# Layer-3 attention on the slot path: the normalised weights as one exponential of a difference of logs, with the ACT, GpSimd, VectorE and TensorE handshakes reworked

A Trainium2 kernel in raw Bass, reviewed for correctness before it was run.

## The reference

~~~python
import numpy as np
import jax
import jax.numpy as jnp
def _softmax(x, axis=-1):
    return jax.nn.softmax(x, axis=axis)
def _gelu(x):
    return jax.nn.gelu(x, approximate=True)
def _silu(x):
    return jax.nn.silu(x)
def _sigmoid(x):
    return jax.nn.sigmoid(x)
def _layernorm(x, axis=-1, eps=1e-05):
    m = jnp.mean(x, axis=axis, keepdims=True)
    v = jnp.var(x, axis=axis, keepdims=True)
    return (x - m) / jnp.sqrt(v + eps)
def _scatter_add(tgt, idx, src, axis=0):
    return tgt.at[idx].add(src)
def _segment_sum(src, seg, n):
    return jax.ops.segment_sum(src, seg, n)
kernel_name = 'mk_adj_preln_d4_adj_r2_5a9217'
def setup_inputs(seed: int=0):
    np.random.seed(seed)
    _w = jnp.asarray
    def _rec_inputs():
        import jax
        import jax.numpy as jnp
        _gk = jax.random.key(seed)
        x = 0.0002141 + 1 * jax.random.normal(jax.random.fold_in(_gk, 1), (2048, 128), jnp.float32)
        _a = jax.random.bernoulli(jax.random.fold_in(_gk, 2), 0.000976562, (2048, 2048))
        _af = _a.astype(jnp.float32)
        adj = _af
        return (x, adj)
    x, adj = _rec_inputs()
    def _L0_gnn_setup():
        import jax, jax.numpy as jnp
        import numpy as np
        N = 3072
        IN_F = 128
        OUT_F = 128
        H = 4
        OUT_PER_HEAD = OUT_F // H
        ALPHA = 0.2
        NEG_BIG = -9000000000000000.0
        key = jax.random.key(seed)
        k1, k2, k3, k4 = jax.random.split(key, 4)
        h_mat = jax.random.normal(k1, (N, IN_F), dtype=jnp.float32)
        adj = (jax.random.uniform(k2, (N, N)) < 0.05).astype(jnp.float32)
        weight = jax.random.normal(k3, (IN_F, H * OUT_PER_HEAD), dtype=jnp.float32) * (1.0 / np.sqrt(IN_F))
        att_weight = jax.random.normal(k4, (H, 2 * OUT_PER_HEAD), dtype=jnp.float32) * (1.0 / np.sqrt(OUT_PER_HEAD))
        return {'h_mat': h_mat, 'adj': adj, 'weight': weight, 'att_weight': att_weight}
    _L0_gnn_all = _L0_gnn_setup()
    _L0_gnn_in = {k: v for k, v in _L0_gnn_all.items() if k in ('weight', 'att_weight')}
    del _L0_gnn_all
    def _L1_gnn_setup():
        import jax, jax.numpy as jnp
        import numpy as np
        N, E, D = (4096, 4096, 128)
        key = jax.random.key(seed)
        k1, k2 = jax.random.split(key)
        X = jax.random.normal(k1, (N, D), dtype=jnp.float32)
        H = jax.random.uniform(k2, (N, E), dtype=jnp.float32)
        return {'X': X, 'H': H}
    _L1_gnn_all = _L1_gnn_setup()
    _L1_gnn_in = {k: v for k, v in _L1_gnn_all.items() if k in ()}
    del _L1_gnn_all
    def _L2_gnn_setup():
        import jax, jax.numpy as jnp
        import numpy as np
        N, C_IN, C_OUT, K = (4096, 128, 128, 3)
        key = jax.random.key(seed)
        k1, k2, k3 = jax.random.split(key, 3)
        x = jax.random.normal(k1, (N, C_IN), dtype=jnp.float32)
        L = jax.random.normal(k2, (N, N), dtype=jnp.float32) / np.sqrt(N).astype(np.float32)
        W = jax.random.normal(k3, (K, C_OUT, C_IN), dtype=jnp.float32) / np.sqrt(C_IN).astype(np.float32)
        return {'x': x, 'L': L, 'W': W}
    _L2_gnn_all = _L2_gnn_setup()
    _L2_gnn_in = {k: v for k, v in _L2_gnn_all.items() if k in ('W',)}
    del _L2_gnn_all
    def _L3_gnn_setup():
        import jax, jax.numpy as jnp
        import numpy as np
        N_NODE = 2048
        N_FEA_IN = 128
        N_FEA_OUT = 128
        key = jax.random.key(seed)
        k_x, k_a, k_w, k_att = jax.random.split(key, 4)
        stdv_w = 1.0 / np.sqrt(N_FEA_OUT)
        stdv_a = 1.0 / np.sqrt(2 * N_FEA_OUT)
        X = jax.random.normal(k_x, (N_NODE, N_FEA_IN), dtype=jnp.float32)
        A = jax.random.uniform(k_a, (N_NODE, N_NODE), dtype=jnp.float32)
        W = jax.random.uniform(k_w, (N_FEA_IN, N_FEA_OUT), minval=-stdv_w, maxval=stdv_w, dtype=jnp.float32)
        a = jax.random.uniform(k_att, (1, 2 * N_FEA_OUT), minval=-stdv_a, maxval=stdv_a, dtype=jnp.float32)
        return {'X': X, 'A': A, 'W': W, 'a': a}
    _L3_gnn_all = _L3_gnn_setup()
    _L3_gnn_in = {k: v for k, v in _L3_gnn_all.items() if k in ('W', 'a')}
    del _L3_gnn_all
    return {'x': x, 'adj': adj, 'L0_gnn_weight': _L0_gnn_in['weight'], 'L0_gnn_att_weight': _L0_gnn_in['att_weight'], 'L2_gnn_W': _L2_gnn_in['W'], 'L3_gnn_W': _L3_gnn_in['W'], 'L3_gnn_a': _L3_gnn_in['a']}
def reference(x, adj, L0_gnn_weight, L0_gnn_att_weight, L2_gnn_W, L3_gnn_W, L3_gnn_a):
    import jax
    import jax.numpy as jnp
    def _L0_gnn_ref(h_mat, adj, weight, att_weight):
        import jax, jax.numpy as jnp
        import numpy as np
        N = 3072
        IN_F = 128
        OUT_F = 128
        H = 4
        OUT_PER_HEAD = OUT_F // H
        ALPHA = 0.2
        NEG_BIG = -9000000000000000.0
        n = h_mat.shape[0]
        wh = jnp.matmul(h_mat, weight).reshape(n, H, OUT_PER_HEAD)
        a_src = att_weight[:, :OUT_PER_HEAD]
        a_dst = att_weight[:, OUT_PER_HEAD:]
        logit_parent = jnp.einsum('nhf,hf->nh', wh, a_src)
        logit_child = jnp.einsum('nhf,hf->nh', wh, a_dst)
        e = jax.nn.leaky_relu(logit_parent[:, None, :] + logit_child[None, :, :], ALPHA)
        att = jnp.where(adj[..., None] > 0, e, NEG_BIG)
        att = jax.nn.softmax(att, axis=1)
        h_prime = jnp.einsum('njh,jhf->nhf', att, wh)
        return h_prime.reshape(n, -1)
    def _L1_gnn_ref(X, H):
        import jax, jax.numpy as jnp
        import numpy as np
        N, E, D = (4096, 4096, 128)
        msg = jnp.matmul(H.T, X)
        inv_deg = 1.0 / H.sum(axis=0)
        inv_deg = jnp.where(jnp.isinf(inv_deg), 0.0, inv_deg)
        return msg * inv_deg[:, None]
    def _L2_gnn_ref(x, L, W):
        import jax, jax.numpy as jnp
        import numpy as np
        N, C_IN, C_OUT, K = (4096, 128, 128, 3)
        k = W.shape[0]
        T0 = x
        T1 = L @ x
        out = T0 @ W[0].T
        if k > 1:
            out = out + T1 @ W[1].T
        for j in range(2, k):
            T2 = 2.0 * (L @ T1) - T0
            out = out + T2 @ W[j].T
            T0, T1 = (T1, T2)
        return out
    def _L3_gnn_ref(X, A, W, a):
        import jax, jax.numpy as jnp
        import numpy as np
        N_NODE = 2048
        N_FEA_IN = 128
        N_FEA_OUT = 128
        XW = jnp.matmul(X, W)
        f = W.shape[1]
        s_col = jnp.matmul(XW, a[0, :f])
        s_row = jnp.matmul(XW, a[0, f:])
        Z1 = jax.nn.leaky_relu(s_row[:, None] + s_col[None, :], negative_slope=0.01)
        den = jnp.exp(Z1)
        num = jnp.matmul(A, den)
        att = jnp.where(num != 0, den / jnp.where(num != 0, num, 1.0), 0.0)
        H = jnp.matmul(A, jnp.matmul(att, XW))
        return H
    h = jnp.maximum(_layernorm(x, axis=-1), 0.0)
    x = x + _L0_gnn_ref(h, adj, L0_gnn_weight, L0_gnn_att_weight)
    h = jnp.maximum(_layernorm(x, axis=-1), 0.0)
    x = x + _L1_gnn_ref(h, adj)
    h = jnp.maximum(_layernorm(x, axis=-1), 0.0)
    x = x + _L2_gnn_ref(h, adj, L2_gnn_W)
    h = jnp.maximum(_layernorm(x, axis=-1), 0.0)
    x = x + _L3_gnn_ref(h, adj, L3_gnn_W, L3_gnn_a)
    return x
_drawn_inputs = setup_inputs
def setup_inputs(seed=0):
    import zlib
    import numpy as np
    out = dict(_drawn_inputs(seed))
    spreads = {}
    factors = {'L0_gnn_att_weight': 3.122}
    for name, (base, spread) in spreads.items():
        noise = np.random.default_rng([zlib.crc32(name.encode()), seed]).standard_normal(out[name].shape)
        drawn = base * np.exp(spread * noise) if base else spread * noise
        out[name] = jnp.asarray(drawn.astype(out[name].dtype))
    for name, factor in factors.items():
        out[name] = (out[name] * factor).astype(out[name].dtype)
    return out
~~~

## The kernel before

This version passed the check below.

Parts that the change does not touch are left out, as marked.

~~~python
import concourse.bass as bass
from concourse import mybir
from contextlib import ExitStack
F32 = mybir.dt.float32
F32R = mybir.dt.float32r
I32 = mybir.dt.int32
BF16 = mybir.dt.bfloat16
ALU = mybir.AluOpType
ACT = mybir.ActivationFunctionType
AX_X = mybir.AxisListType.X
P = 128
N = 2048
T = N // P
D = 128
H = 4
F = D // H
F1 = F + 1
HALF = N // 2
HT = T // 2
BANK = 512
PW = 3 * D + 2
PC = 3 * D + 1
WC = H * F1 + H
CHUNKS = ((0, 5), (5, 10), (10, 16))
NC = len(CHUNKS)
EPS = 1e-5
TINY = 1.2e-38
KB = 1024
LOW = 1.25
def gnn_stack(nc, x, adj, w0, att0, w2, w3, a3, out):
    ctx = ExitStack()
    with ctx:
        def at(name, kb, shape, dt=F32):
            return nc.alloc_sbuf_tensor_at(name, shape, dt, offset=int((kb + LOW) * KB))
        def sem(name):
            return ctx.enter_context(nc.semaphore(name))
        A = at("A", 0, [P, T, N], BF16)
        ATr = at("ATr", 0, [P, T, HALF], F32R)
        AT = at("AT", 64, [P, T, N], BF16)
        X = at("X", 128, [P, T, D])
        WX = at("WX", 136, [P, T, WC])
        WH = WX[:, :, 0:H * F1].rearrange("p t (h f) -> p t h f", f=F1)
        B = 144.5
# ... lines 44 to 58 left out
        O = at("O", B + 57, [P, T, H, F1])
# ... lines 60 to 62 left out
        G = [at(f"G_{b}", B + 4 * b, [P, T, P], BF16) for b in range(2)]
# ... lines 64 to 91 left out
        XW = at("XW", 204, [P, T, D])
# ... lines 93 to 95 left out
        pcs3 = at("pcs3", 176.5, [P, T, PW], BF16)
        s3 = [at("s3_0", 189, [P, T, D]), at("s3_1", 197, [P, T, D])]
        denc = [at(f"denc_{b}", 24 * b, [P, NC, N]) for b in range(2)]
        dTc = [at(f"dTc_{b}", 48 + 8 * b, [P, T, P]) for b in range(2)]
        G3 = [at(f"G3_{b}", 136 + 4 * b, [P, T, P], BF16) for b in range(2)]
        yc = [[at(f"yc_{b}{c}", 152 + 8 * b + 2 * c, [P, BANK]) for c in range(4)] for b in range(2)]
        E01 = at("E01", 168, [P, N])
        Eb = at("Eb", 176, [P, T, P], BF16)
        ATc3 = [at(f"ATc3_{b}", 196 + 1.5 * b, [P, NC, P]) for b in range(2)]
        tc = [at(f"tc_{b}", 199 + 2 * b, [P, BANK]) for b in range(2)]
        top = [(LOW + 212.5) * KB]
        def const(name, shape, dt=F32):
            size = 1
            for n in shape[1:]:
                size *= n
            size = -(-size * (2 if dt == BF16 else 4) // 32) * 32
            t = nc.alloc_sbuf_tensor_at(name, shape, dt, offset=int(top[0]))
            top[0] += size
            return t
# ... lines 115 to 153 left out
        bank = [ctx.enter_context(nc.psum_tensor(f"bank{i}", [P, BANK], F32)) for i in range(8)]
# ... lines 155 to 202 left out
        g3_ready = sem("g3_ready")
        g3_used = sem("g3_used")
        rc_seq = sem("rc_seq")
        e3_copied = sem("e3_copied")
        er_ready = sem("er_ready")
        u3_ready = sem("u3_ready")
        denc_ready = sem("denc_ready")
        num3_bank = sem("num3_bank")
        ln_ready = sem("ln_ready")
        y_ready = sem("y_ready")
        t_ready = sem("t_ready")
        s_ready = sem("s_ready")
        z3_ready = sem("z3_ready")
        z3_leaky = sem("z3_leaky")
        dT3_ready = sem("dT3_ready")
        att3_ready = sem("att3_ready")
        att3_used = sem("att3_used")
        un3_kept = sem("un3_kept")
        guard_ready = sem("guard_ready")
        cur_ready = sem("cur_ready")
        uv_ready = sem("uv_ready")
        uv_free = sem("uv_free")
        p_ready = sem("p_ready")
        p_free = sem("p_free")
# ... lines 227 to 249 left out
        rec_seq = sem("rec_seq")
        act_seq = sem("act_seq")
        leaky_ready = sem("leaky_ready")
        dmax = sem("dmax")
        x_final = sem("x_final")
        passed = sem("passed")
        stored = sem("stored")
        CREDIT = {uv_free: 2, p_free: 2, oT_ready: 4, o_turned: 2, o_kept: 2, at_copied: 4, mm_copied: 2,
                  some_ready: 2, gathered: 2, w_copied: 2, e_copied: 2, rows_bank: 4, zc_less: 2, pc_ready: 4,
                  g3_used: 2, e3_copied: 2, num3_bank: 8, t_ready: 4, att3_ready: 8, att3_used: 8, un3_kept: 2,
                  pc_used: 4, zc_ready: 2, num_bank: 4, num_free: 4, att_ready: 2, att_free: 2}
        def apart(engine):
            engine.sem_inc(passed, 1)
        def choose(engine, layer, by_slots, over_all):
            first = layer == 0
            engine.wait_ge(choice, 2 if first else 3)
            flag = engine.alloc_register(f"dense_{layer}_" + str(engine.engine).split(".")[-1])
            engine.reg_load(flag, (dense if first else dense3)[0:1, 0:1])
            with engine.If_ne(flag, 0):
# ... lines 269 to 271 left out
        def sweep(engine, tile_step):
# ... lines 273 to 277 left out
            for it in range(T - 2, T):
                tile_step(it, it % 2)
        def within(it, ahead):
            return not isinstance(it, int) or 0 <= it + ahead < T
        def rounds(engine, lead, follow):
# ... lines 283 to 292 left out
            follow(T - 1, 3)
        def steps(engine, lead, follow, turn=None):
            lead(0, 0, 0)
            for half in range(2):
# ... lines 297 to 324 left out
        def _(pool):
            for free, count in CREDIT.items():
                pool.sem_inc(free, count)
            nc.gpsimd.memset(ones[:, :], 1.0).then_inc(const_ready, 1)
            nc.gpsimd.memset(zeros[:, :], 0.0).then_inc(const_ready, 1)
            nc.gpsimd.memset(power[:, :], -0.5).then_inc(const_ready, 1)
            nc.gpsimd.memset(WH[:, :, :, F:F1], 1.0).then_inc(const_ready, 1)
            nc.gpsimd.memset(onesb[:, :], 1.0).then_inc(const_ready, 1)
            pool.wait_ge(const_ready, 5)
            nc.gpsimd.affine_select(out=ident[:, :], in_=ones[:, :], compare_op=ALU.is_equal, fill=0.0, base=0,
                                    pattern=[[-1, P]], channel_multiplier=1).then_inc(const_ready, 1)
            pool.wait_ge(const_ready, 6)
            nc.gpsimd.tensor_copy(identb[:, :], ident[:, :]).then_inc(const_ready, 1)
            def rstd_of(layer):
                pool.wait_ge(var_ready, layer + 1)
# ... lines 340 to 370 left out
            def over_all():
                pool.wait_ge(guard_ready, 5)
                pool.wait_ge(bc_copied, 16)
                with pool.Fori(0, 2) as g:
                    for e in range(2):
                        h = 2 * g + e
                        pool.wait_ge(oT_ready, 4 * g + 2 * e + 2)
                        nc.gpsimd.tensor_copy(whc[e][:, :, :], WH[:, :, bass.ds(h, 1), :].rearrange("p t o f -> p t (o f)")).then_inc(cur_ready, 1)
                        nc.gpsimd.tensor_copy(cc[e][:, :], c1col[:, bass.ds(h, 1), :].rearrange("p o t -> p (o t)")).then_inc(cur_ready, 1)
                        nc.gpsimd.tensor_copy(cc2[e][:, :], c2col[:, bass.ds(h, 1), :].rearrange("p o t -> p (o t)")).then_inc(cur_ready, 1)
                        for half in range(2):
                            for k in range(4):
# ... lines 383 to 387 left out
            def row_diagonals(it, b):
                for k, col in enumerate((pcol, mcol)):
# ... lines 390 to 392 left out
                    nc.gpsimd.tensor_tensor(rows[b % 2][:, k, :, :],
                                            ident[:, :].unsqueeze(1).to_broadcast([P, H, P]),
                                            col[:, bass.ds(it, 1), :].rearrange("p o h -> p (o h)").unsqueeze(2)
                                            .to_broadcast([P, H, P]), ALU.mult).then_inc(rows_ready, 1)
            def next_diagonals(it, b):
                if not isinstance(it, int) or it < T - 1:
                    row_diagonals(it + 1, (b + 1) % 4)
            def less_m(it, b):
# ... lines 401 to 403 left out
                nc.gpsimd.tensor_tensor(z, z, mB[b % 2][:, :].unsqueeze(1).to_broadcast([P, NC, H * P]),
                                        ALU.subtract).then_inc(zc_less, 1)
            def by_slots():
                row_diagonals(0, 0)
# ... lines 408 to 419 left out
            def over_all3():
                def z_step(jt, s=None):
                    for q in range(2):
                        if s is not None:
# ... lines 424 to 426 left out
                        nc.gpsimd.tensor_tensor(zb[q][:, :, :],
                                                cB3[:, bass.ds(jt * P, P)].unsqueeze(1).to_broadcast([P, HT, P]),
                                                r3[:, HT * q:HT * q + HT].unsqueeze(2).to_broadcast([P, HT, P]),
                                                ALU.add).then_inc(z_ready, 1)
                def lo_step(s, jt, b):
                    for q in range(2):
                        pool.wait_ge(den_ready, 2 * s + q + 1)
                        qs = slice(HT * q, HT * q + HT)
                        nc.gpsimd.tensor_tensor(den_lo[b][:, qs, :], zb[q][:, :, :], den_hi[b][:, qs, :].bitcast(F32),
                                                ALU.subtract).then_inc(lo_ready, 1)
                    if isinstance(jt, int) and jt == T - 1:
                        if s == T - 1:
                            z_step(0, s)
                    else:
                        z_step(jt + 1, s)
                def att_step(s, jt, b, half):
                    for c in range(2):
                        pool.wait_ge(rec_ready, 2 * s + c + 1)
                        nc.gpsimd.tensor_tensor(mx[c][:, :], dT[c][:, :], mx[c][:, :], ALU.mult).then_inc(att_ready, 1)
                z_step(0)
                steps(pool, lo_step, att_step)
            def z3(it, b):
                pool.wait_ge(att3_ready, 4 * it + 4)
                if not isinstance(it, int):
                    apart(pool)
                nc.gpsimd.tensor_tensor(dTc[b][:, :, :], rB3[:, bass.ds(it * P, P)].unsqueeze(1).to_broadcast([P, T, P]),
                                        c3[:, :].unsqueeze(2).to_broadcast([P, T, P]), ALU.add).then_inc(z3_ready, 1)
            def att3(it, b, c):
                pool.wait_ge(dT3_ready, it + 1)
                pool.wait_ge(s_ready, 4 * it + c + 1)
                nc.gpsimd.tensor_tensor(yc[b][c][:, :], yc[b][c][:, :],
                                        dTc[b][:, 4 * c:4 * c + 4, :].rearrange("p j i -> p (j i)"),
                                        ALU.mult).then_inc(att3_ready, 1)
            def tile3(it, b):
                if within(it, 1):
                    z3(it + 1, 1 - b)
                att3(it, b, 0)
                att3(it, b, 1)
                att3(it, b, 2)
                att3(it, b, 3)
            def by_slots3():
                z3(0, 0)
                sweep(pool, tile3)
            choose(pool, 3, by_slots3, over_all3)
        @block.scalar
        def _(act):
            act.dma_start(W0[:, :], w0).then_inc(w_loaded, 16)
            act.dma_start(attB[:, :, :].rearrange("p h f -> p (h f)"),
                          att0.rearrange("h f -> (h f)").partition_broadcast(P)).then_inc(w_loaded, 16)
# ... lines 476 to 479 left out
            def turn_h(dst, use):
                for q in range(4):
                    act.wait_ge(hT_banks, 4 * use + q + 1)
                    nc.scalar.copy(dst[:, q * BANK:(q + 1) * BANK], bank[q][:, :]).then_inc(hT_ready, 1)
            turn_h(hT0, 0)
            for n in range(16):
                act.wait_ge(bc_bank, n + 1)
                nc.scalar.copy(cB[n // 4][:, (n % 4) * BANK:(n % 4 + 1) * BANK], bank[4 + n % 2][:, :]).then_inc(bc_copied, 1)
            with act.Fori(0, HT) as g:
                for b in range(2):
                    act.wait_ge(a_loaded[b], 16 * g + 16)
                    nc.scalar.copy(A[:, bass.ds(2 * g + b, 1), :].rearrange("p o n -> p (o n)"), a32[b][:, :]).then_inc(a_ready, 1)
            def over_all():
                with act.Fori(0, 2) as g:
                    for e in range(2):
                        for half in range(2):
                            u = 4 * g + 2 * e + half
                            for k in range(4):
                                n = 16 + 4 * u + k
                                lo = HALF * half + BANK * (k % 2)
                                act.wait_ge(bc_bank, n + 1)
                                nc.scalar.copy((pmB, p2B)[k // 2][:, lo:lo + BANK], bank[4 + k % 2][:, :]).then_inc(bc_copied, 1)
                            act.wait_ge(bc_copied, 16 + 4 * u + 4)
                            act.wait_ge(cur_ready, 6 * g + 3 * e + 3)
                            hs = slice(HALF * half, HALF * half + HALF)
                            for jt in range(T):
                                act.wait_ge(uv_free, T * u + jt + 1)
                                nc.scalar.activation(ub[jt % 2][:, :], pmB[:, hs], ACT.Exp, bias=cc[e][:, jt:jt + 1]).then_inc(uv_ready, 1)
                                nc.scalar.activation(vb[jt % 2][:, :], p2B[:, hs], ACT.Exp, bias=cc2[e][:, jt:jt + 1]).then_inc(uv_ready, 1)
                            act.wait_ge(p_free, T * u + T + 2)
                            act.wait_ge(o_turned, u + 1)
                            nc.scalar.copy(oT[half][:, 0:BANK], bank[2 * half][0:F1, :])
                            nc.scalar.copy(oT[half][:, BANK:HALF], bank[2 * half + 1][0:F1, :]).then_inc(oT_ready, 1)
            def slot_logits(it, b):
                act.wait_ge(gathered, it + 3)
                act.wait_ge(pc_used, it + 1)
                nc.scalar.copy(wc[b][:, :, :].rearrange("p c w -> p (c w)"), bank[b % 2][:, 0:NC * WC]).then_inc(w_copied, 1)
                act.wait_ge(rows_bank, 2 * it + 6)
                act.wait_ge(zc_less, it + 1)
# ... lines 519 to 531 left out
            def slot_exp(it, b):
                act.wait_ge(zc_less, it + 3)
                z = zc[b][:, :, :, :].rearrange("p c h i -> p (c h i)")
                nc.scalar.activation(z, z, ACT.Exp).then_inc(zc_exp, 1)
                if not isinstance(it, int) or it > 0:
                    copy_output(it - 1)
# ... lines 538 to 559 left out
            for k in range(8):
                act.wait_ge(bc_bank, 48 + k + 1)
                nc.scalar.copy((cB3, rB3)[k // 4][:, (k % 4) * BANK:(k % 4 + 1) * BANK], bank[4 + k % 2][:, :]).then_inc(bc_copied, 1)
            act.wait_ge(bc_copied, 56)
            def over_all3():
                def den_step(s, jt, b):
                    act.wait_ge(num_bank, 2 * s + 2)
                    for q in range(2):
                        z = zb[q][:, :, :]
                        act.wait_ge(leaky_ready, 2 * s + q + 1)
                        nc.scalar.activation(z, z, ACT.Exp).then_inc(act_seq, 1)
                        act.wait_ge(act_seq, 2 * s + q + 1)
                        nc.scalar.copy(den_hi[b][:, HT * q:HT * q + HT, :], z).then_inc(den_ready, 1)
                def dT_step(s, jt, b, half):
                    for c in range(2):
# ... lines 575 to 578 left out
                        nc.scalar.activation(dv[c][:, :], rB3[:, lo:lo + BANK], ACT.Exp, bias=c3s[:, bass.ds(jt, 1)],
                                             scale=0.01).then_inc(dT_ready, 1)
                    act.wait_ge(att_free, s + 1)
                    nc.scalar.copy(xwc[b][:, :], XW[:, bass.ds(jt, 1), :].rearrange("p o f -> p (o f)")).then_inc(xw_cur, 1)
                steps(act, den_step, dT_step)
                for q in range(4):
                    act.wait_ge(u_bank, q + 1)
                    nc.scalar.copy(uT[:, q * BANK:(q + 1) * BANK], bank[4 + q][:, :]).then_inc(uT_ready, 1)
                for q in range(4):
                    act.wait_ge(u_turned, q + 1)
                    nc.scalar.copy(Un[:, 4 * q:4 * q + 4, :].rearrange("p t f -> p (t f)"), bank[q][:, :]).then_inc(un_ready, 1)
            def exp_er(it, b):
                act.wait_ge(e3_copied, it + 3)
                if within(it, -2):
                    act.wait_ge(denc_ready, 3 * it - 3)
                nc.scalar.activation(er[b][:, :], rc[b][:, :], ACT.Exp, scale=0.01).then_inc(er_ready, 1)
            def exp_u(it, b, c):
                act.wait_ge(e3_copied, it + 3)
                act.wait_ge(num3_bank, 4 * it + 4)
                nc.scalar.activation(denc[b][:, c, :], cB3[:, :], ACT.Exp, bias=rc[b][:, c:c + 1]).then_inc(u3_ready, 1)
            def exp_ln(it, b, c):
                n = 4 * it + c
                act.wait_ge(num3_bank, n + 9)
                act.wait_ge(att3_used, n + 1)
                nc.scalar.activation(yc[b][c][:, :], bank[c][:, :], ACT.Ln).then_inc(ln_ready, 1)
                act.wait_ge(ln_ready, n + 1)
                nc.scalar.activation(yc[b][c][:, :], yc[b][c][:, :], ACT.Exp, scale=-1.0).then_inc(y_ready, 1)
            def exp_dT(it, b):
                act.wait_ge(z3_leaky, it + 1)
                z = dTc[b][:, :, :].rearrange("p j i -> p (j i)")
                nc.scalar.activation(z, z, ACT.Exp).then_inc(dT3_ready, 1)
            def tile3(it, b):
                if within(it, 1):
                    exp_er(it + 1, 1 - b)
                for c in range(4):
                    if within(it, 1) and c < NC:
                        exp_u(it + 1, 1 - b, c)
                    exp_ln(it, b, c)
                if within(it, 1):
                    exp_dT(it + 1, 1 - b)
            def by_slots3():
                nc.scalar.preload_act_table_set("natural_log_exp_and_others")
                nc.scalar.activation(E01[:, :], cB3[:, :], ACT.Exp, scale=0.01).then_inc(e01_ready, 1)
                exp_er(0, 0)
                for c in range(NC):
                    exp_u(0, 0, c)
                exp_dT(0, 0)
                sweep(act, tile3)
            choose(act, 3, by_slots3, over_all3)
            products(acc3, 3 * T)
        @block.tensor
        def _(pe):
            def turn_h(src, layer, use):
                pe.wait_ge(h_ready, layer + 1)
                for t in range(T):
                    last = nc.tensor.transpose(bank[t // 4][:, P * (t % 4):P * (t % 4) + P], src[:, t, :], ident[:, :])
                    if t % 4 == 3:
                        last.then_inc(hT_banks, 1)
# ... lines 637 to 794 left out
            pe.wait_ge(over_ready, 2)
            nc.tensor.matmul(bank[7][:, 0:1], ones[:, :], over3[:, :], start=True, stop=True).then_inc(over_bank, 1)
            def over_all3():
                for c in range(4):
# ... lines 799 to 831 left out
            def gather3(it, b):
                pe.wait_ge(g3_ready, it + 1)
                pe.wait_ge(e3_copied, it + 1)
                for c, (first, end) in enumerate(CHUNKS):
                    for jt in range(first, end):
                        nc.tensor.matmul(bank[4 + b][:, P * c:P * c + P], G3[b][:, jt, :],
                                         AT[:, jt, bass.ds(it * P, P)], start=jt == first, stop=jt == end - 1 and c > 0)
                    if c == 0:
                        nc.tensor.matmul(bank[4 + b][:, 0:P], Eb[:, bass.ds(it, 1), :].rearrange("p o s -> p (o s)"),
                                         identb[:, :], start=False, stop=True)
                    for jt in range(first, end):
                        last = nc.tensor.matmul(bank[4 + b][:, P * NC + 3 * c:P * NC + 3 * c + 3], G3[b][:, jt, :],
                                                rp[:, jt, :], start=jt == first, stop=jt == end - 1)
                last.then_inc(g3_used, 1)
            def num3(it, b, c):
                pe.wait_ge(denc_ready, 3 * it + 3)
                pe.wait_ge(t_ready, 4 * it + c + 1)
                for k in range(4):
                    j0 = P * (4 * c + k)
                    for part in range(NC):
                        last = nc.tensor.matmul(bank[c][:, P * k:P * k + P], denc[b][:, part, j0:j0 + P],
                                                ATc3[b][:, part, :], start=part == 0, stop=part == NC - 1)
                last.then_inc(num3_bank, 1)
            def u3(it, b, c):
                pe.wait_ge(att3_ready, 4 * it + c + 9)
                if c == 0:
                    pe.wait_ge(un3_kept, it + 1)
                for k in range(4):
                    last = nc.tensor.matmul(bank[6 + b][:, 0:D], yc[b][c][:, P * k:P * k + P], XW[:, 4 * c + k, :],
                                            start=c == 0 and k == 0, stop=c == 3 and k == 3)
                last.then_inc(att3_used, 1)
            def tile3(it, b):
                for c in range(4):
                    num3(it, b, c)
# ... lines 866 to 879 left out
        def _(dve):
# ... lines 881 to 885 left out
            def layernorm(layer, dst):
# ... lines 887 to 892 left out
                nc.vector.tensor_scalar(var[:, :], mv[:, :, 1:2].rearrange("p t o -> p (t o)"), EPS, None,
                                        ALU.add).then_inc(var_ready, 1)
                dve.wait_ge(rstd_ready, layer + 1)
                for t in range(T):
# ... lines 897 to 899 left out
                done[0] += 1
                nc.vector.tensor_scalar(dst[:, :, :], dst[:, :, :], 0.0, None, ALU.max).then_inc(vec, 1)
                dve.wait_ge(vec, done[0])
                dve.sem_inc(h_ready, 1)
            def split(src, dst, rest):
# ... lines 905 to 907 left out
                nc.vector.tensor_tensor(dst[:, :, 2 * D:3 * D], rest[:, :, :], dst[:, :, D:2 * D],
                                        ALU.subtract).then_inc(pieces_ready, 1)
            def join(src, dst):
                then(nc.vector.tensor_tensor(dst[:, :, :], src[:, :, 2 * D:3 * D], src[:, :, D:2 * D], ALU.add))
# ... lines 912 to 915 left out
            then(nc.vector.tensor_copy(W2[:, :, :].rearrange("p k o -> p (k o)"), bank[6][:, 0:3 * D]))
            nc.vector.tensor_tensor(W2[:, 0, :], W2[:, 0, :], W2[:, 2, :], ALU.subtract).then_inc(w2_ready, 1)
            for q in range(4):
                dve.wait_ge(proj_banks, q + 1)
# ... lines 920 to 937 left out
            for it in range(T):
# ... lines 939 to 944 left out
                nc.vector.tensor_scalar(some[:, it, :], bank[6 + it % 2][:, 0:T], 0.0, None,
                                        ALU.is_gt).then_inc(some_ready, 1)
                for h in range(H):
                    last = nc.vector.tensor_tensor_reduce(out=junk[:, :], in0=A[:, it, :], in1=cB[h][:, :], scale=1.0,
# ... lines 949 to 963 left out
            then(nc.vector.tensor_reduce(over[:, :], slots[:, :, :].rearrange("p i j -> p (i j)"), AX_X, ALU.max))
            then(nc.vector.tensor_scalar(over[:, :], over[:, :], float(P - 1), None, ALU.is_gt))
            dve.sem_inc(over_ready, 1)
            nc.vector.tensor_copy(slotb[:, :, :], slots[:, :, :]).then_inc(choice, 1)
            dve.wait_ge(over_bank, 1)
            nc.vector.tensor_scalar(dense[:, :], bank[5][:, 0:1], 0.0, None, ALU.is_gt).then_inc(choice, 1)
            def finish(o):
                Ow, Osw = (t[:, :, :, :].rearrange("p t h f -> p t (h f)") for t in (o, Os))
                then(nc.vector.tensor_scalar(tcol[:, :, :].unsqueeze(3), o[:, :, :, F:F1], 0.0, None, ALU.is_equal))
                then(nc.vector.tensor_scalar(mk[:, :], tcol[:, :, 0:1].rearrange("p t o -> p (t o)"), 1.0, None,
                                             ALU.subtract))
                then(nc.vector.tensor_tensor(Os[:, :, :, :], tcol[:, :, :].unsqueeze(3).to_broadcast([P, T, H, F1]),
                                             wsum[:, :, :].unsqueeze(1).to_broadcast([P, T, H, F1]), ALU.mult))
                then(nc.vector.tensor_tensor(Ow, Ow, Osw, ALU.add))
                then(nc.vector.reciprocal(tcol[:, :, :].unsqueeze(3), o[:, :, :, F:F1]))
                then(nc.vector.tensor_tensor(o[:, :, :, 0:F], o[:, :, :, 0:F],
                                             tcol[:, :, :].unsqueeze(3).to_broadcast([P, T, H, F]), ALU.mult))
                X4 = X[:, :, :].rearrange("p t (h f) -> p t h f", h=H)
                then(nc.vector.tensor_tensor(X4, X4, o[:, :, :, 0:F], ALU.add))
            def over_all():
                dve.wait_ge(pieces0_ready, 17)
                nc.vector.tensor_scalar(p2col[:, :, :].rearrange("p h t -> p t h"), pcol[:, :, :], 0.2, None,
                                        ALU.mult).then_inc(guard_ready, 1)
                nc.vector.tensor_tensor(pmcol[:, :, :].rearrange("p h t -> p t h"), pcol[:, :, :], mcol[:, :, :],
                                        ALU.subtract).then_inc(guard_ready, 1)
                nc.vector.tensor_scalar(c2col[:, :, :], c1col[:, :, :], 0.2, None, ALU.mult).then_inc(guard_ready, 1)
                dve.wait_ge(guard_ready, 4)
                nc.vector.tensor_tensor(p2col[:, :, :].rearrange("p h t -> p t h"),
                                        p2col[:, :, :].rearrange("p h t -> p t h"), mcol[:, :, :],
                                        ALU.subtract).then_inc(guard_ready, 1)
                dve.wait_ge(at_copied, 2 * T + 4)
                with dve.Fori(0, 2) as g:
# ... lines 996 to 1022 left out
            def edges_and_leaky(it, b):
# ... lines 1024 to 1027 left out
                nc.vector.tensor_copy(ATc[b % 2][:, :, :].rearrange("p c i -> p (c i)"),
                                      bank[2 + b % 2][:, 0:NC * P]).then_inc(e_copied, 1)
                dve.wait_ge(zc_ready, it + 3)
                z = zc[b][:, :, :, :].rearrange("p c h i -> p (c h i)")
                nc.vector.scalar_tensor_tensor(z, z, 0.2, z, ALU.mult, ALU.max).then_inc(zc_leaky, 1)
            def mask(it, b):
                dve.wait_ge(zc_exp, it + 1)
# ... lines 1035 to 1081 left out
            for k, col in enumerate((c3, r3)):
                then(nc.vector.tensor_tensor(pr3[:, :, :], XW[:, :, :],
                                             a3B[:, k:k + 1, :].to_broadcast([P, T, D]), ALU.mult))
                last = nc.vector.tensor_reduce(col[:, :], pr3[:, :, :], AX_X, ALU.add)
                then(last)
            nc.vector.tensor_scalar(c3s[:, :], c3[:, :], 0.01, None, ALU.mult).then_inc(logits_ready, 1)
            then(nc.vector.tensor_tensor(inv[:, :], c3[:, :], c3[:, :], ALU.mult))
            then(nc.vector.tensor_tensor(deg[:, :], r3[:, :], r3[:, :], ALU.mult))
            then(nc.vector.tensor_tensor(inv[:, :], inv[:, :], deg[:, :], ALU.max))
            then(nc.vector.tensor_reduce(over3[:, :], inv[:, :], AX_X, ALU.max))
            then(nc.vector.tensor_scalar(over3[:, :], over3[:, :], 100.0, None, ALU.is_gt))
            nc.vector.tensor_tensor(over3[:, :], over3[:, :], over[:, :], ALU.max).then_inc(over_ready, 1)
            dve.wait_ge(over_bank, 2)
            nc.vector.tensor_scalar(dense3[:, :], bank[7][:, 0:1], 0.0, None, ALU.is_gt).then_inc(choice, 1)
            def over_all3():
                def leaky_step(s, jt, b):
                    for q in range(2):
                        dve.wait_ge(z_ready, 2 * s + q + 1)
                        nc.vector.scalar_tensor_tensor(zb[q][:, :, :], zb[q][:, :, :], 0.01, zb[q][:, :, :], ALU.mult,
                                                       ALU.max).then_inc(leaky_ready, 1)
                def rec_step(s, jt, b, half):
                    dve.wait_ge(att_free, s + 2)
                    for c in range(2):
                        dve.wait_ge(num_bank, 2 * s + c + 5)
                        nc.vector.tensor_scalar(mx[c][:, :], bank[2 * b + c][:, :], TINY, None, ALU.max).then_inc(rec_seq, 1)
                        dve.wait_ge(dT_ready, 2 * s + c + 1)
                        nc.vector.tensor_tensor(dT[c][:, :], dT[c][:, :], dv[c][:, :], ALU.max).then_inc(dmax, 1)
                        dve.wait_ge(dmax, 2 * s + c + 1)
                        nc.vector.scalar_tensor_tensor(dT[c][:, :], bank[2 * b + c][:, :], 0.0, dT[c][:, :],
                                                       ALU.not_equal, ALU.mult).then_inc(num_free, 1)
                        dve.wait_ge(rec_seq, 2 * s + c + 1)
                        dve.wait_ge(num_free, 2 * s + c + 5)
# ... lines 1114 to 1118 left out
                dve.wait_ge(un_ready, 4)
            def one_hot3(it, b):
                dve.wait_ge(g3_used, it + 1)
                if not isinstance(it, int):
                    apart(dve)
# ... lines 1124 to 1126 left out
            def edges3(it, b):
                dve.wait_ge(g3_used, it + 3)
                dve.wait_ge(num3_bank, 4 * it + 4)
                nc.vector.tensor_copy(ATc3[b][:, :, :].rearrange("p c i -> p (c i)"), bank[4 + b][:, 0:NC * P])
                pieces = bank[4 + b][:, NC * P:NC * P + 3 * NC].rearrange("p (c k) -> p c k", k=3)
# ... lines 1132 to 1135 left out
                dve.wait_ge(rc_seq, 3 * it + 1)
                nc.vector.tensor_tensor(r_of, r_of, pieces[:, :, 1:2], ALU.add).then_inc(rc_seq, 1)
                dve.wait_ge(rc_seq, 3 * it + 2)
                nc.vector.tensor_tensor(r_of, r_of, pieces[:, :, 0:1], ALU.add).then_inc(rc_seq, 1)
                dve.wait_ge(rc_seq, 3 * it + 3)
                dve.sem_inc(e3_copied, 1)
            def den3(it, b, c):
                dve.wait_ge(er_ready, it + 1)
                dve.wait_ge(u3_ready, 3 * it + c + 1)
                nc.vector.scalar_tensor_tensor(denc[b][:, c, :], E01[:, :], er[b][:, c:c + 1], denc[b][:, c, :],
                                               ALU.mult, ALU.max).then_inc(denc_ready, 1)
            def newton3(it, b, c):
                n = 4 * it + c
                dve.wait_ge(y_ready, n + 1)
                if not isinstance(n, int) or n >= 2:
                    dve.wait_ge(s_ready, n - 1)
                nc.vector.tensor_tensor(tc[c % 2][:, :], bank[c][:, :], yc[b][c][:, :], ALU.mult).then_inc(t_ready, 1)
                dve.wait_ge(t_ready, n + 5)
                nc.vector.scalar_tensor_tensor(yc[b][c][:, :], tc[c % 2][:, :], 2.0, yc[b][c][:, :], ALU.subtract,
                                               ALU.mult).then_inc(s_ready, 1)
            def leaky3(it, b):
                dve.wait_ge(z3_ready, it + 1)
                z = dTc[b][:, :, :].rearrange("p j i -> p (j i)")
                nc.vector.scalar_tensor_tensor(z, z, 0.01, z, ALU.mult, ALU.max).then_inc(z3_leaky, 1)
            def keep3(it, b):
                dve.wait_ge(att3_used, 4 * it + 12)
                if not isinstance(it, int):
                    apart(dve)
                nc.vector.tensor_tensor(Un[:, bass.ds(it, 1), :].rearrange("p o f -> p (o f)"), bank[6 + b][:, 0:D],
                                        mk[:, bass.ds(it, 1)].to_broadcast([P, D]), ALU.mult).then_inc(un3_kept, 1)
            def tile3(it, b):
                if within(it, 1):
                    edges3(it + 1, 1 - b)
                for c in range(4):
                    if within(it, 1):
                        if c < NC:
                            den3(it + 1, 1 - b, c)
                        else:
                            leaky3(it + 1, 1 - b)
                    newton3(it, b, c)
                    if c == 1 and within(it, 2):
                        one_hot3(it + 2, b)
                if within(it, -1):
                    keep3(it - 1, 1 - b)
            def by_slots3():
                nc.vector.tensor_copy(rp[:, :, 0:1], r3[:, :].unsqueeze(2)).then_inc(rp_ready, 1)
                nc.vector.memset(Eb[:, :, :], 0.0).then_inc(rp_ready, 1)
                dve.wait_ge(rp_ready, 2)
                nc.vector.tensor_tensor(r3[:, :].unsqueeze(2), r3[:, :].unsqueeze(2), rp[:, :, 0:1],
                                        ALU.subtract).then_inc(rp_ready, 1)
                dve.wait_ge(rp_ready, 3)
                nc.vector.tensor_copy(rp[:, :, 1:2], r3[:, :].unsqueeze(2)).then_inc(rp_ready, 1)
                nc.vector.tensor_scalar(Eb[:, :, P - 1:P], mk[:, :].unsqueeze(2), 1.0, None, ALU.add)
                dve.wait_ge(rp_ready, 4)
                nc.vector.tensor_tensor(rp[:, :, 2:3], r3[:, :].unsqueeze(2), rp[:, :, 1:2],
                                        ALU.subtract).then_inc(rp_ready, 1)
                one_hot3(0, 0)
                one_hot3(1, 1)
                edges3(0, 0)
                dve.wait_ge(e01_ready, 1)
                for c in range(NC):
                    den3(0, 0, c)
                leaky3(0, 0)
                sweep(dve, tile3)
                keep3(T - 1, 1)
                dve.wait_ge(un3_kept, T + 2)
            choose(dve, 3, by_slots3, over_all3)
            then(nc.vector.memset(pcs3[:, :, 3 * D:PW], 1.0))
            split(Un[:, :, :], pcs3, s3[0])
            dve.wait_ge(mm_copied, 4 * T + 2)
            join(acc3, s3[1])
            nc.vector.tensor_tensor(X[:, :, :], X[:, :, :], s3[1][:, :, :], ALU.add).then_inc(x_final, 1)
_INS = ["x", "adj", "L0_gnn_weight", "L0_gnn_att_weight", "L2_gnn_W", "L3_gnn_W", "L3_gnn_a"]
def kernel(**inputs):
# ... lines 1210 to 1215 left out
    for name in _INS:
        a = np.ascontiguousarray(inputs[name])
        arrays[f"in_{name}"] = a
        args.append(nc.dram_tensor(f"in_{name}", a.shape, mb.dt.from_np(a.dtype), kind="ExternalInput").ap())
    args.append(nc.dram_tensor("out_0", (N, D), mb.dt.float32, kind="ExternalOutput").ap())
# ... lines 1221 to 1224 left out
~~~

## The change

On the sparse slot path of layer 3 the change computes each attention weight as exp(leaky(z) − ln(num)). It replaces a reciprocal built from Ln, Exp and a Newton step and then multiplied by exp(z). ScalarE takes Ln straight out of PSUM, GpSimd subtracts it from the leaky logits, and ScalarE exponentiates one chunk later, so VectorE drops out of the per-chunk chain. The row mask `mk` changes sign because the Newton step's minus sign is gone. The guard that picks the dense path is tightened to logits of magnitude 5.

~~~diff
--- before.py
+++ after.py
@@ -101,9 +101,8 @@
         yc = [[at(f"yc_{b}{c}", 152 + 8 * b + 2 * c, [P, BANK]) for c in range(4)] for b in range(2)]
         E01 = at("E01", 168, [P, N])
         Eb = at("Eb", 176, [P, T, P], BF16)
         ATc3 = [at(f"ATc3_{b}", 196 + 1.5 * b, [P, NC, P]) for b in range(2)]
-        tc = [at(f"tc_{b}", 199 + 2 * b, [P, BANK]) for b in range(2)]
         top = [(LOW + 212.5) * KB]
         def const(name, shape, dt=F32):
             size = 1
             for n in shape[1:]:
@@ -208,14 +207,11 @@
         u3_ready = sem("u3_ready")
         denc_ready = sem("denc_ready")
         num3_bank = sem("num3_bank")
         ln_ready = sem("ln_ready")
-        y_ready = sem("y_ready")
-        t_ready = sem("t_ready")
-        s_ready = sem("s_ready")
+        less3_ready = sem("less3_ready")
         z3_ready = sem("z3_ready")
         z3_leaky = sem("z3_leaky")
-        dT3_ready = sem("dT3_ready")
         att3_ready = sem("att3_ready")
         att3_used = sem("att3_used")
         un3_kept = sem("un3_kept")
         guard_ready = sem("guard_ready")
@@ -255,9 +251,9 @@
         passed = sem("passed")
         stored = sem("stored")
         CREDIT = {uv_free: 2, p_free: 2, oT_ready: 4, o_turned: 2, o_kept: 2, at_copied: 4, mm_copied: 2,
                   some_ready: 2, gathered: 2, w_copied: 2, e_copied: 2, rows_bank: 4, zc_less: 2, pc_ready: 4,
-                  g3_used: 2, e3_copied: 2, num3_bank: 8, t_ready: 4, att3_ready: 8, att3_used: 8, un3_kept: 2,
+                  g3_used: 2, e3_copied: 2, num3_bank: 8, ln_ready: 4, less3_ready: 8, att3_used: 8, un3_kept: 2,
                   pc_used: 4, zc_ready: 2, num_bank: 4, num_free: 4, att_ready: 2, att_free: 2}
         def apart(engine):
             engine.sem_inc(passed, 1)
         def choose(engine, layer, by_slots, over_all):
@@ -445,26 +441,24 @@
                         nc.gpsimd.tensor_tensor(mx[c][:, :], dT[c][:, :], mx[c][:, :], ALU.mult).then_inc(att_ready, 1)
                 z_step(0)
                 steps(pool, lo_step, att_step)
             def z3(it, b):
-                pool.wait_ge(att3_ready, 4 * it + 4)
+                pool.wait_ge(less3_ready, 4 * it + 4)
                 if not isinstance(it, int):
                     apart(pool)
                 nc.gpsimd.tensor_tensor(dTc[b][:, :, :], rB3[:, bass.ds(it * P, P)].unsqueeze(1).to_broadcast([P, T, P]),
                                         c3[:, :].unsqueeze(2).to_broadcast([P, T, P]), ALU.add).then_inc(z3_ready, 1)
-            def att3(it, b, c):
-                pool.wait_ge(dT3_ready, it + 1)
-                pool.wait_ge(s_ready, 4 * it + c + 1)
-                nc.gpsimd.tensor_tensor(yc[b][c][:, :], yc[b][c][:, :],
-                                        dTc[b][:, 4 * c:4 * c + 4, :].rearrange("p j i -> p (j i)"),
-                                        ALU.mult).then_inc(att3_ready, 1)
+            def less3(it, b, c):
+                n = 4 * it + c
+                pool.wait_ge(z3_leaky, it + 1)
+                pool.wait_ge(ln_ready, n + 5)
+                nc.gpsimd.tensor_tensor(yc[b][c][:, :], dTc[b][:, 4 * c:4 * c + 4, :].rearrange("p j i -> p (j i)"),
+                                        yc[b][c][:, :], ALU.subtract).then_inc(less3_ready, 1)
             def tile3(it, b):
                 if within(it, 1):
                     z3(it + 1, 1 - b)
-                att3(it, b, 0)
-                att3(it, b, 1)
-                att3(it, b, 2)
-                att3(it, b, 3)
+                for c in range(4):
+                    less3(it, b, c)
             def by_slots3():
                 z3(0, 0)
                 sweep(pool, tile3)
             choose(pool, 3, by_slots3, over_all3)
@@ -595,36 +589,35 @@
             def exp_u(it, b, c):
                 act.wait_ge(e3_copied, it + 3)
                 act.wait_ge(num3_bank, 4 * it + 4)
                 nc.scalar.activation(denc[b][:, c, :], cB3[:, :], ACT.Exp, bias=rc[b][:, c:c + 1]).then_inc(u3_ready, 1)
-            def exp_ln(it, b, c):
+            def ln3(it, b, c):
                 n = 4 * it + c
                 act.wait_ge(num3_bank, n + 9)
                 act.wait_ge(att3_used, n + 1)
                 nc.scalar.activation(yc[b][c][:, :], bank[c][:, :], ACT.Ln).then_inc(ln_ready, 1)
-                act.wait_ge(ln_ready, n + 1)
-                nc.scalar.activation(yc[b][c][:, :], yc[b][c][:, :], ACT.Exp, scale=-1.0).then_inc(y_ready, 1)
-            def exp_dT(it, b):
-                act.wait_ge(z3_leaky, it + 1)
-                z = dTc[b][:, :, :].rearrange("p j i -> p (j i)")
-                nc.scalar.activation(z, z, ACT.Exp).then_inc(dT3_ready, 1)
+            def exp_att(it, b, c):
+                act.wait_ge(less3_ready, 4 * it + c + 9)
+                nc.scalar.activation(yc[b][c][:, :], yc[b][c][:, :], ACT.Exp).then_inc(att3_ready, 1)
             def tile3(it, b):
                 if within(it, 1):
                     exp_er(it + 1, 1 - b)
                 for c in range(4):
                     if within(it, 1) and c < NC:
                         exp_u(it + 1, 1 - b, c)
-                    exp_ln(it, b, c)
-                if within(it, 1):
-                    exp_dT(it + 1, 1 - b)
+                    ln3(it, b, c)
+                    if c > 0:
+                        exp_att(it, b, c - 1)
+                    elif within(it, -1):
+                        exp_att(it - 1, 1 - b, 3)
             def by_slots3():
                 nc.scalar.preload_act_table_set("natural_log_exp_and_others")
                 nc.scalar.activation(E01[:, :], cB3[:, :], ACT.Exp, scale=0.01).then_inc(e01_ready, 1)
                 exp_er(0, 0)
                 for c in range(NC):
                     exp_u(0, 0, c)
-                exp_dT(0, 0)
                 sweep(act, tile3)
+                exp_att(T - 1, 1, 3)
             choose(act, 3, by_slots3, over_all3)
             products(acc3, 3 * T)
         @block.tensor
         def _(pe):
@@ -844,17 +837,17 @@
                                                 rp[:, jt, :], start=jt == first, stop=jt == end - 1)
                 last.then_inc(g3_used, 1)
             def num3(it, b, c):
                 pe.wait_ge(denc_ready, 3 * it + 3)
-                pe.wait_ge(t_ready, 4 * it + c + 1)
+                pe.wait_ge(ln_ready, 4 * it + c + 1)
                 for k in range(4):
                     j0 = P * (4 * c + k)
                     for part in range(NC):
                         last = nc.tensor.matmul(bank[c][:, P * k:P * k + P], denc[b][:, part, j0:j0 + P],
                                                 ATc3[b][:, part, :], start=part == 0, stop=part == NC - 1)
                 last.then_inc(num3_bank, 1)
             def u3(it, b, c):
-                pe.wait_ge(att3_ready, 4 * it + c + 9)
+                pe.wait_ge(att3_ready, 4 * it + c + 1)
                 if c == 0:
                     pe.wait_ge(un3_kept, it + 1)
                 for k in range(4):
                     last = nc.tensor.matmul(bank[6 + b][:, 0:D], yc[b][c][:, P * k:P * k + P], XW[:, 4 * c + k, :],
@@ -969,10 +962,10 @@
             nc.vector.tensor_scalar(dense[:, :], bank[5][:, 0:1], 0.0, None, ALU.is_gt).then_inc(choice, 1)
             def finish(o):
                 Ow, Osw = (t[:, :, :, :].rearrange("p t h f -> p t (h f)") for t in (o, Os))
                 then(nc.vector.tensor_scalar(tcol[:, :, :].unsqueeze(3), o[:, :, :, F:F1], 0.0, None, ALU.is_equal))
-                then(nc.vector.tensor_scalar(mk[:, :], tcol[:, :, 0:1].rearrange("p t o -> p (t o)"), 1.0, None,
-                                             ALU.subtract))
+                then(nc.vector.tensor_scalar(mk[:, :], tcol[:, :, 0:1].rearrange("p t o -> p (t o)"), -1.0, 1.0,
+                                             ALU.mult, ALU.add))
                 then(nc.vector.tensor_tensor(Os[:, :, :, :], tcol[:, :, :].unsqueeze(3).to_broadcast([P, T, H, F1]),
                                              wsum[:, :, :].unsqueeze(1).to_broadcast([P, T, H, F1]), ALU.mult))
                 then(nc.vector.tensor_tensor(Ow, Ow, Osw, ALU.add))
                 then(nc.vector.reciprocal(tcol[:, :, :].unsqueeze(3), o[:, :, :, F:F1]))
@@ -1088,9 +1081,9 @@
             then(nc.vector.tensor_tensor(inv[:, :], c3[:, :], c3[:, :], ALU.mult))
             then(nc.vector.tensor_tensor(deg[:, :], r3[:, :], r3[:, :], ALU.mult))
             then(nc.vector.tensor_tensor(inv[:, :], inv[:, :], deg[:, :], ALU.max))
             then(nc.vector.tensor_reduce(over3[:, :], inv[:, :], AX_X, ALU.max))
-            then(nc.vector.tensor_scalar(over3[:, :], over3[:, :], 100.0, None, ALU.is_gt))
+            then(nc.vector.tensor_scalar(over3[:, :], over3[:, :], 25.0, None, ALU.is_gt))
             nc.vector.tensor_tensor(over3[:, :], over3[:, :], over[:, :], ALU.max).then_inc(over_ready, 1)
             dve.wait_ge(over_bank, 2)
             nc.vector.tensor_scalar(dense3[:, :], bank[7][:, 0:1], 0.0, None, ALU.is_gt).then_inc(choice, 1)
             def over_all3():
@@ -1143,17 +1136,8 @@
                 dve.wait_ge(er_ready, it + 1)
                 dve.wait_ge(u3_ready, 3 * it + c + 1)
                 nc.vector.scalar_tensor_tensor(denc[b][:, c, :], E01[:, :], er[b][:, c:c + 1], denc[b][:, c, :],
                                                ALU.mult, ALU.max).then_inc(denc_ready, 1)
-            def newton3(it, b, c):
-                n = 4 * it + c
-                dve.wait_ge(y_ready, n + 1)
-                if not isinstance(n, int) or n >= 2:
-                    dve.wait_ge(s_ready, n - 1)
-                nc.vector.tensor_tensor(tc[c % 2][:, :], bank[c][:, :], yc[b][c][:, :], ALU.mult).then_inc(t_ready, 1)
-                dve.wait_ge(t_ready, n + 5)
-                nc.vector.scalar_tensor_tensor(yc[b][c][:, :], tc[c % 2][:, :], 2.0, yc[b][c][:, :], ALU.subtract,
-                                               ALU.mult).then_inc(s_ready, 1)
             def leaky3(it, b):
                 dve.wait_ge(z3_ready, it + 1)
                 z = dTc[b][:, :, :].rearrange("p j i -> p (j i)")
                 nc.vector.scalar_tensor_tensor(z, z, 0.01, z, ALU.mult, ALU.max).then_inc(z3_leaky, 1)
@@ -1165,17 +1149,13 @@
                                         mk[:, bass.ds(it, 1)].to_broadcast([P, D]), ALU.mult).then_inc(un3_kept, 1)
             def tile3(it, b):
                 if within(it, 1):
                     edges3(it + 1, 1 - b)
-                for c in range(4):
-                    if within(it, 1):
-                        if c < NC:
-                            den3(it + 1, 1 - b, c)
-                        else:
-                            leaky3(it + 1, 1 - b)
-                    newton3(it, b, c)
-                    if c == 1 and within(it, 2):
-                        one_hot3(it + 2, b)
+                    for c in range(NC):
+                        den3(it + 1, 1 - b, c)
+                    leaky3(it + 1, 1 - b)
+                if within(it, 2):
+                    one_hot3(it + 2, b)
                 if within(it, -1):
                     keep3(it - 1, 1 - b)
             def by_slots3():
                 nc.vector.tensor_copy(rp[:, :, 0:1], r3[:, :].unsqueeze(2)).then_inc(rp_ready, 1)
@@ -1184,9 +1164,9 @@
                 nc.vector.tensor_tensor(r3[:, :].unsqueeze(2), r3[:, :].unsqueeze(2), rp[:, :, 0:1],
                                         ALU.subtract).then_inc(rp_ready, 1)
                 dve.wait_ge(rp_ready, 3)
                 nc.vector.tensor_copy(rp[:, :, 1:2], r3[:, :].unsqueeze(2)).then_inc(rp_ready, 1)
-                nc.vector.tensor_scalar(Eb[:, :, P - 1:P], mk[:, :].unsqueeze(2), 1.0, None, ALU.add)
+                nc.vector.tensor_scalar(Eb[:, :, P - 1:P], mk[:, :].unsqueeze(2), -1.0, 1.0, ALU.mult, ALU.add)
                 dve.wait_ge(rp_ready, 4)
                 nc.vector.tensor_tensor(rp[:, :, 2:3], r3[:, :].unsqueeze(2), rp[:, :, 1:2],
                                         ALU.subtract).then_inc(rp_ready, 1)
                 one_hot3(0, 0)
~~~

## The check

The check is the build for the chip, then a run in the instruction-level simulator with its race detector on. The run must end, and the outputs must be finite and agree with the reference within bounds. The ways it can end:

A. it passes
B. a data race: two accesses to the same memory (SBUF, PSUM or DRAM) that nothing orders, a PSUM bank conflict among them
C. a semaphore race: a wait that different increments can meet, or an increment or clear that is not ordered with a wait and can change what the wait sees
D. deadlock or hang: instructions wait on each other for ever, whether the build finds the cycle, the simulator stops, or the run times out
E. NaN or inf turns up in an output or on the way
F. wrong values: finite, but they differ from the reference by more than the check allows
G. a read of memory that was never written or still holds another tile's data, or an access out of bounds
H. the build refuses the kernel: no space, an operand or instruction that the hardware rules do not allow, or a check of the builder such as low-precision accumulation
I. the chip stops the program with an error

## The review, before the run

Below, n = 4·it + c. Credits are added by GpSimd at the start.

**`yc[b][c]`: ScalarE writes, GpSimd rewrites, ScalarE rewrites, TensorE reads.**
- `ln3` waits `att3_used >= n + 1`. With credit 8 that is `u3(it-2, c)`, the last reader of the buffer.
- `less3` waits `ln_ready >= n + 5`, which is credit 4 plus n+1 Lns.
- `exp_att` waits `less3_ready >= 4*it + c + 9`, which is credit 8 plus n+1.
- `u3` waits `att3_ready >= n + 1`. That semaphore lost its credit and the `+9` became `+1`, so the two agree.

**PSUM banks 0–3.** `num3(it, c)` waits `ln_ready >= 4*it + c + 1`, which is the Ln of (it−1, c). VectorE no longer reads these banks, so Ln is the only reader. `ln3` waits `num3_bank >= n + 9`, its own matmuls.

**`dTc[b]`.** `z3(it)` waits `less3_ready >= 4*it + 4`, so every `less3` of it−2 has read it. Those had waited on `z3_leaky`, so VectorE's earlier write is ordered too. `less3` waits `z3_leaky >= it + 1`. ScalarE no longer touches this buffer.

**`denc`, `er`, `rc`, `ATc3`, `G3`.** Their waits are unchanged and none relied on Newton. `exp_u(it+1)` needs all of `num3(it-1)`. `exp_er` needs `den3` of two tiles earlier. `edges3` needs `num3` of two tiles earlier.

**Deadlock, engine by engine for tile it.**
- ScalarE runs ln(it,0), exp_att(it−1,3), exp_u(it+1,1), ln(it,1), exp_att(it,0), exp_u(it+1,2), and so on.
- `exp_att(it,0)` needs `less3(it,0)`, which needs `leaky3(it)`. VectorE did that in its tile it−1.
- VectorE's `den3(it+1, 2)` then needs ln(it,1), hence `num3(it,1)`. `one_hot3(it+2)` now follows it. Before the change it followed `newton3(it,1)`, which also needed `num3(it,1)`, so any place TensorE gave `gather3(it+2)` is still reachable.
- `z3(it+1)` precedes `less3(it, ·)` on GpSimd, so `leaky3(it+1)` is not blocked.

The place that deserves least trust is the TensorE tile, whose body is left out. `exp_att(it,3)` now runs only after ln(it+1,0). If `u3(it,3)` were issued before `num3(it+1,0)`, the engines would wait in a ring. What is shown points the other way. `keep3(it-1)` sits in VectorE's tile it, `keep3(T-1, 1)` is drained after the sweep, and banks 6 and 7 and `yc` are doubled. That fits `u3(it-1)` interleaved after `num3(it)`. Even a one-chunk lag, num(it,0) then u3(it−1,3), works.

**Ends of the sweep.** Tile 0 skips `exp_att(-1, ·)` through `within(it, -1)`. The last `exp_att(T - 1, 1, 3)` follows the sweep with the right parity, 15 % 2 = 1. `less3_ready` ends at 8+64, `ln_ready` at 4+64 and `att3_ready` at 64. Each final wait is met exactly.

**Semaphore mixing.** `ln_ready` gets GpSimd credits and then ScalarE increments, the scheme `t_ready` had. The credits precede everything layer 3 depends on.

**After the sweep.** `un3_kept >= T + 2` follows u3, exp_att, less3 and ln of the last chunk. The overlay of `pcs3` and `s3` on `Eb` and `ATc3` is therefore ordered. Removing `tc` frees space only.

**Signs.** `mk = -tcol + 1` is 1 for rows with edges and 0 for empty rows. `Eb = -mk + 1` still marks the empty rows, as `mk + 1` did with the old sign. Attention is now positive and the mask positive, so the product is as before. The left-out lines are unlikely to use `mk`, since its old sign served only Newton.

**Numerics.** `Eb` gives an empty row a one in slot 127, so num > 0 and Ln is finite. Without Newton the error is that of one Ln and one Exp. The Trainium skill's ScalarE page measures exp at up to 165 ULP, near 2e-5, and the old path had the same error in exp(z). Logits here have a spread of roughly 0.2, so the bound of 5 leaves the path choice unchanged. The Ln and Exp set stays preloaded.

**Build.** `tensor_scalar(-1.0, 1.0, mult, add)` is the ordinary two-op form. GpSimd operands are all SBUF.

A 86%, B 3%, C 2%, D 4%, E 1%, F 3%, G 0.3%, H 0.5%, I 0.2%.
Forecast: A.

## The result

The version passed the check.

## Why

The pass fits the counts below. Credits come from `pool.sem_inc(free, count)`, and n = 4·it + c.

**`yc[b][c]`.** One generation of this buffer passes ScalarE, GpSimd, ScalarE, TensorE.
- `act.wait_ge(att3_used, n + 1)` with credit 8 asks for n − 7 finished `u3`. The last of these is `u3(it-2, c)`, the previous reader.
- `pool.wait_ge(ln_ready, n + 5)` with credit 4 asks for n + 1 Lns.
- `act.wait_ge(less3_ready, 4 * it + c + 9)` with credit 8 asks for n + 1 subtractions.
- `pe.wait_ge(att3_ready, 4 * it + c + 1)` has no credit and asks for n + 1 exponentials.

The last pair had to change together. Had the credit of 8 stayed with the `+1`, `u3` could have read `yc` before the exponential. Had the `+9` stayed without the credit, `u3(0, 0)` would have asked for nine exponentials, and the ninth comes after `ln3(2, 0)`, which waits for `u3(0, 0)`: a hang.

**Banks 0–3.** `pe.wait_ge(ln_ready, 4 * it + c + 1)` with credit 4 waits for the Ln of (it−1, c). With Newton gone, that Ln is the bank's only reader on layer 3's slot path in the lines shown. Without the credit, `num3(0, 0)` and the first Ln would have waited for each other.

**`dTc[b]`.** `pool.wait_ge(less3_ready, 4 * it + 4)` covers all four subtractions of tile it−2. Each of those had waited on `z3_leaky`, so VectorE's write is ordered too. Without the credit of 8, `z3(0, 0)`, which precedes every `less3` in code order, would have hung.

**Progress.** On ScalarE `exp_att(it, 3)` comes after `ln3(it+1, 0)`, which needs `num3(it+1, 0)` from TensorE. A TensorE order with `u3(it, 3)` ahead of `num3(it+1, 0)` would close a ring. The body of TensorE's `tile3` is largely left out. The doubled banks `6 + b` and `keep3(it - 1, 1 - b)` fit a delayed `u3`.

**Ends.** `within(it, -1)` skips the exponential before tile 0, and `exp_att(T - 1, 1, 3)` after the sweep supplies the last. The final waits ask for exactly what exists: `ln_ready` 68 = 4 + 64, `less3_ready` 72 = 8 + 64, `att3_ready` 64.

**Signs.** The Newton step yielded −1/num, and the old `mk` was −1 on rows with edges. Now the weight is positive and `mk` is 1 there, 0 on empty rows. `Eb` as `-mk + 1` is still 1 only on empty rows. Had the old `mk + 1` stayed, rows with edges would have got a 2 in slot 127, which is a false term in num. Had the old `mk` and the old `Eb` line both stayed, layer 3's contribution would have changed sign.

**Finiteness.** An empty row's num contains the exponential from slot 127, so Ln does not see zero. The guard at 25.0 on squared logits limits each logit to 5, so sums stay within 10.

**Not settled.** Nothing printed says which branch `choose` took. The inputs give logits with a spread of about 0.17, and the mean degree is about 2, so the slot branch is expected. The tolerance is not printed either, so the numerical margin is unknown. None of the slips above was run.

## On a chip

The accuracy of the chip's Ln is open: the Newton correction is gone, and the Trainium skill's ScalarE page gives a measured error for exp (up to 165 ULP on [1,2)) but none for Ln. An absolute error in Ln becomes a relative error in every attention weight. Nothing shown ran on a chip.

## The review in hindsight

The forecast was right. The step that decided it was turning each wait into its credit plus a count of finished instructions and following one generation of `yc` through all four. In particular it paired the dropped credit on `att3_ready` with the change from `+9` to `+1`.

It also named the ring that a TensorE order could close, and did not claim to have ruled that out from left-out lines.

Two steps were thinner than they read. "Without Newton the error is that of one Ln and one Exp" was followed by a size for Exp only. Newton used to correct the error of Ln and of the Exp that followed it, and no figure for Ln was available. "Logits here have a spread of roughly 0.2" was stated without the arithmetic. It follows from the ranges of `W` and `a`: the entries of `W` have deviation 0.051, those of `a` 0.036, and the ReLU'd layernorm row has norm about 8, which gives about 0.17.

## What to carry to other kernels

When a stage is taken out of a chain between engines, rewrite each wait as its credit plus the number of finished instructions it asks for. Check that credit and offset moved together on every semaphore whose role changed. Then check each engine's code order for a ring when one engine starts to lag by a chunk. If a sign moves from one factor to another, follow every other use of the mask that carried it.
